# A change to a kernel

A Trainium2 kernel in raw Bass. Each change is traced through the code before it is run; then its result is given, and at the end why.

## The inputs

The reference program's inputs, by name, type and shape:

~~~text
x: float32 [100000, 16]
src: int32 [150000]
dst: int32 [150000]
L0_gnn_W1: float32 [64, 32]
L0_gnn_b1: float32 [64]
L0_gnn_W2: float32 [16, 64]
L0_gnn_b2: float32 [16]
L1_gnn_W_enc0: float32 [16, 128]
L1_gnn_b_enc0: float32 [128]
L1_gnn_W_enc1: float32 [128, 128]
L1_gnn_b_enc1: float32 [128]
L1_gnn_W_conv: float32 [128, 128]
L1_gnn_b_conv: float32 [128]
L1_gnn_ln_g: float32 [128]
L1_gnn_ln_b: float32 [128]
L1_gnn_W_dec0: float32 [128, 128]
L1_gnn_b_dec0: float32 [128]
L1_gnn_W_dec1: float32 [128, 16]
L1_gnn_b_dec1: float32 [16]
~~~

## The kernel

This version passes the check below. Parts that the changes do not touch are left out, as marked.

~~~python
import concourse.bass as bass
from concourse import mybir
from contextlib import ExitStack
F32 = mybir.dt.float32
F16 = mybir.dt.float16
I32 = mybir.dt.int32
ALU = mybir.AluOpType
ACT = mybir.ActivationFunctionType
AX = mybir.AxisListType.X
P = 128
D0 = 16
HID = 64
D = 128
TW = D0 + 2
WIDE = 56
SLOTS = 8
ET = 8
LN_EPS = 1e-5
FAR = 1 << 20
class Steps:
    def __init__(self, eng, sem):
        self.eng, self.sem, self.base, self.n, self.per = eng, sem, 0, 0, 0
# ... lines 23 to 29 left out
    def link(self, ins):
        ins.then_inc(self.sem, 1)
        self.n += 1
        self.eng.wait_ge(self.sem, self.base + self.n)
def spread(ap, n):
    return ap.unsqueeze(len(ap.shape)).to_broadcast([*ap.shape, n])
def along(ap, n):
    return ap.unsqueeze(1).to_broadcast([ap.shape[0], n, ap.shape[1]])
# ... lines 38 to 42 left out
def live_turns(eng, body, more_sb, n):
    more = eng.value_load(more_sb[0:1, 0:1], min_val=0, max_val=n - 1)
    body(0)
    if n > 1:
        with eng.Fori(1, n) as i:
            with eng.If(i <= more):
                body(i)
            eng.nop()
    return more
# ... lines 52 to 57 stand in the diff
        unit = 2 * WIDE
        self.S = -(-N // (P * unit)) * unit
        self.NP = P * self.S
        self.PAD = self.NP - 1
# ... lines 62 to 70 stand in the diff
        sb = lambda n, s, d: ctx.enter_context(nc.sbuf_tensor(n, s, d))
        sem = lambda n: ctx.enter_context(nc.semaphore(n))
        ends = sb("a_ends", [P, 2, L], I32)
        endf = sb("a_endf", [P, 2, L], F32)
        quo = sb("a_quo", [P, 2, L], F32)
        quo_i = sb("a_quo_i", [P, 2, L], I32)
# ... lines 77 to 82 left out
        base = sb("a_base", [P, 4], F32)
# ... lines 84 to 93 left out
        zero = sb("a_zero", [P, S * D0 // 4], F32)
# ... lines 95 to 97 left out
        ends_ready = sem("a_ends_ready"); ends_padded = sem("a_ends_padded"); zero_ready = sem("a_zero_ready")
        step = sem("a_step"); totals = sem("a_totals"); bases = sem("a_bases")
# ... lines 100 to 106 left out
        attr_ready = sem("a_attr_ready"); stored = sem("a_stored"); zeroed = sem("a_zeroed")
# ... lines 108 to 115 left out
        def _(sp):
            sp.wait_ge(ends_padded, 1)
            for a, v in enumerate((src, dst)):
                sp.dma_start(ends[0:full, a, :], v[0:full * L].rearrange("(p c) -> p c", c=L)).then_inc(ends_ready, 16)
                sp.dma_start(ends[full:full + 1, a, 0:rest], v[full * L:z.E].rearrange("(p c) -> p c", p=1)).then_inc(ends_ready, 16)
            sp.wait_ge(fill_ready, 1)
            sp.dma_start(T["edges"].rearrange("(p c) w -> p (c w)", p=P), fill[:, :]).then_inc(filled, 16)
            sp.wait_ge(zero_ready, 1)
            for name in ("acc_s", "acc_d"):
# ... lines 125 to 132 stand in the diff
            sp.wait_ge(items_ready, 1)
            def body(i):
                for h in range(2):
                    if not isinstance(i, int):
                        sp.wait_ge(hot_ready, i * (2 * ET) + (h - 1) * ET)
                    c = (2 * i + h) * ET
                    sp.dma_start(keyb[h][:, :, :], keys[:, bass.ds(c, ET), :]).then_inc(keyb_ready[h], 16)
                    if not isinstance(i, int):
                        sp.wait_ge(packed[h], i * (16 * ET))
                    sp.dma_start(itemb[h][:, :, :], item[:, bass.ds(c, ET), :]).then_inc(itemb_ready[h], 16)
# ... lines 143 to 152 left out
            sp.wait_ge(zeroed, 16 * 13)
        @block.gpsimd
        def _(pool):
            pool.memset(ends[:, :, :], z.PAD).then_inc(ends_padded, 1)
            pool.memset(fill[:, :], z.PAD).then_inc(fill_ready, 1)
            def scatter(h, n):
                pool.wait_ge(filled, 16)
                wait_apart(pool, itemb_ready[h], n, K["passed"])
                for j in range(ET):
                    pool.indirect_dma_start(
                        T["edges"][:, :], bass.IndirectOffsetOnAxis(ap=itemb[h][:, j, 0:1], axis=0),
                        itemb[h][:, j, 1:3], None, bounds_check=z.CAP - 1, oob_is_err=False,
                    ).then_inc(packed[h], 16)
            def body(i):
                for h in range(2):
                    scatter(h, 16 * (i + 1))
# ... lines 169 to 178 left out
        def _(dve):
            v = nc.vector
            st = Steps(dve, step)
            v.memset(zero[:, :], 0.0).then_inc(zero_ready, 1)
            v.memset(onesL[:, :], 1.0)
            st.link(v.memset(zero16[:, :], 0.0))
            dve.wait_ge(ends_ready, 64)
# ... lines 186 to 212 left out
            st.link(v.tensor_scalar(K["more"][:, :], count_i[:, 0:1], both.bit_length() - 1, None, ALU.logical_shift_right))
            v.tensor_copy(count_i[:, 1:2], K["more"][:, :]).then_inc(items_ready, 1)
            def hot(h, n, first):
                dve.wait_ge(keyb_ready[h], n)
                for j in range(ET):
                    q = j % 2
                    if not (first and h == 0 and j < 2):
                        dve.wait_ge(hot_used, hot.base + ET * h + j - 1)
                    v.tensor_scalar(hot_slot[q][:, 0, :], K["iota"][:, 0:S], keyb[h][:, j, 0:1], None, ALU.is_equal)
                    v.tensor_scalar(hot_slot[q][:, 1, :], K["iota"][:, 0:S], keyb[h][:, j, 1:2], None, ALU.is_equal)
                    v.tensor_scalar(hot_part[q][:, 0, :], K["iota"][:, 0:P], keyb[h][:, j, 2:3], None, ALU.is_equal)
                    v.tensor_scalar(hot_part[q][:, 1, :], K["iota"][:, 0:P], keyb[h][:, j, 3:4], None, ALU.is_equal)
                    last = v.tensor_scalar(hot_part[q][:, 2, :], K["iota"][:, 0:P], keyb[h][:, j, 3:4], keyb[h][:, j, 4:5], ALU.is_equal, ALU.mult)
                    last.then_inc(hot_ready, 1)
            def body(i):
                hot.base = i * (2 * ET)
                for h in range(2):
                    hot(h, 16 * (i + 1), isinstance(i, int))
# ... lines 231 to 241 left out
            v.tensor_scalar(root[:, 1, :], hist[:, 1, :], 1.0, None, ALU.add).then_inc(deg_ready, 1)
# ... lines 243 to 248 left out
            v.tensor_tensor(attr[:, :, 2:4].rearrange("p s a -> p a s"), hist[:, 0:2, :], root[:, :, :], ALU.mult).then_inc(attr_ready, 1)
        @block.tensor
        def _(pe):
# ... lines 252 to 254 left out
            t.matmul(psb[:, 1:2], K["ones"][:, :], count_f[:, 1:2], start=True, stop=True).then_inc(bases, 1)
            for j in range(6):
                t.matmul(ps[j][:, 0:half], zero16[:, :], K["iota"][:, 0:half], start=True, stop=False)
            def add(n, j):
# ... lines 259 to 265 left out
            def body(i):
                for j in range(2 * ET):
                    add(i * (2 * ET) + j + 1, j)
            turns(pe, body, TURN)
            if NB % 2:
                for j in range(ET):
                    add(TURN * 2 * ET + j + 1, j)
            for j in range(6):
                last = t.matmul(ps[j][:, 0:half], zero16[:, :], K["iota"][:, 0:half], start=False, stop=True)
            last.then_inc(hist_done, 1)
# ... lines 276 to 285 stand in the diff
        @block.gpsimd
# ... lines 287 to 293 stand in the diff
            for name in ("w_ref", "w_ref_out", "w_self_a", "w_self_b", "w_enc0"):
                last = v.memset(K[name][...], 0.0)
            last.then_inc(cleared, 1)
            v.memset(K["ones"][:, :], 1.0)
            v.memset(K["eps"][:, :], LN_EPS)
            dve.wait_ge(patterns, 1)
            v.tensor_copy(K["iota"][:, :], wide[:, :])
            v.tensor_copy(K["trash"][:, :], chan[:, :])
            v.tensor_scalar(K["ident"][:, :], diff[:, :], 0.0, None, ALU.is_equal)
            v.tensor_scalar(K["earlier"][:, :], diff[:, :], 0.0, None, ALU.is_lt)
            v.tensor_scalar(K["before"][:, :], diff[:, :], 0.0, None, ALU.is_gt).then_inc(made, 1)
        @block.sync
        def _(sp):
# ... lines 307 to 320 left out
            for j in range(SLOTS):
                rows = slice(D0 * j, D0 * (j + 1))
# ... lines 323 to 341 left out
def normalise(v, st, act_turn, x, sums, centred, square, out, width, n):
# ... lines 343 to 345 left out
    st.link(v.tensor_tensor(square, centred, centred, ALU.mult))
    v.tensor_reduce(sums[:, 2, :], square, AX, ALU.add).then_inc(act_turn[0], 1)
    st.eng.wait_ge(act_turn[1], n)
    st.link(v.reciprocal(sums[:, 3, :], sums[:, 3, :]))
    st.link(v.tensor_tensor(square, centred, spread(sums[:, 3, :], width), ALU.mult))
    return v.tensor_scalar(out, square, 0.0, None, ALU.max)
def phase_rows(nc, K, z, T):
# ... lines 353 to 359 stand in the diff
        centred = sb("b_centred", [P, W, D0], F32)
        square = sb("b_square", [P, W, D0], F32)
        sums = sb("b_sums", [P, 4, W], F32)
        loaded = [sem(f"b_loaded{h}") for h in range(2)]
        stored = [sem(f"b_stored{h}") for h in range(2)]
        step = sem("b_step"); ready = sem("b_ready"); var_ready = sem("b_var"); root_ready = sem("b_root")
# ... lines 366 to 370 left out
            def body(i):
                for h in range(2):
                    if not isinstance(i, int):
                        sp.wait_ge(ready, 2 * i + (h - 1))
                    sp.dma_start(xb[h][:, :, :], slots(T["x"], 2 * i + h)).then_inc(loaded[h], 16)
                    sp.dma_start(ab[h][:, :, :], slots(T["attr"], 2 * i + h)).then_inc(loaded[h], 16)
            turns(sp, body, TURN)
        @block.vector
        def _(dve):
            v = nc.vector
            st = Steps(dve, step)
            def body(i):
                st.begin(i)
                for h in range(2):
                    dve.wait_ge(loaded[h], 32 * i + 32)
                    if not isinstance(i, int):
                        dve.wait_ge(stored[h], 16 * i)
                    v.tensor_copy(row[h][:, :, D0:TW], ab[h][:, :, 0:2])
                    normalise(v, st, (var_ready, root_ready), xb[h][:, :, :], sums, centred[:, :, :],
                              square[:, :, :], row[h][:, :, 0:D0], D0, 2 * i + h + 1).then_inc(ready, 1)
            turns(dve, body, TURN)
        @block.scalar
        def _(act):
            def body(i):
                for h in range(2):
                    act.wait_ge(var_ready, 2 * i + h + 1)
                    nc.scalar.activation(sums[:, 3, :], sums[:, 2, :], ACT.Sqrt, bias=K["eps"][:, 0:1],
                                         scale=1.0 / D0).then_inc(root_ready, 1)
                    act.wait_ge(ready, 2 * i + h + 1)
                    act.dma_start(slots(T["rows"], 2 * i + h), row[h][:, :, :]).then_inc(stored[h], 16)
# ... lines 401 to 403 left out
def phase_reflect_edges(nc, K, z, T):
    B = ET * P
    with ExitStack() as ctx:
        sb = lambda n, s, d: ctx.enter_context(nc.sbuf_tensor(n, s, d))
        sem = lambda n: ctx.enter_context(nc.semaphore(n))
        ends = [sb(f"r_ends{h}", [P, ET, 2], I32) for h in range(2)]
        row = [sb(f"r_row{h}", [P, ET, 2, TW], F32) for h in range(2)]
        rowT = sb("r_rowT", [2 * TW, ET, P], F32)
# ... lines 412 to 421 stand in the diff
        msg = sb("r_msg", [P, ET, 2, D0], F32)
        inv = sb("r_inv", [P, ET, 2], F32)
        dot = sb("r_dot", [P, ET, 2], F32)
        coef = sb("r_coef", [P, ET], F32)
        total = [sb(f"r_total{h}", [P, 2, ET, D0], F32) for h in range(2)]
# ... lines 427 to 429 left out
        psR = ctx.enter_context(nc.psum_tensor("r_psR", [P, ET, P], F32))
        psS = ctx.enter_context(nc.psum_tensor("r_psS", [P, 2, ET, D0], F32))
        ends_ready = [sem(f"r_ends_ready{h}") for h in range(2)]
# ... lines 433 to 439 stand in the diff
        block = ctx.enter_context(nc.Block())
        rows_of = lambda t, k: t[bass.ds(k * B, B), :].rearrange("(p j) w -> p j w", j=ET)
        @block.sync
        def _(sp):
# ... lines 444 to 479 stand in the diff
            def body(i):
                for h in range(2):
                    k = 2 * i + h
                    pe.wait_ge(endf_ready, k + 1)
                    for a in range(2):
                        if not (isinstance(i, int) and h == 0 and a == 0):
                            pe.wait_ge(numbers_used, 2 * k + a)
                        for j in range(ET):
                            last = t.matmul(psR[:, j, :], endf[:, j, a:a + 1].to_broadcast([P, P]), K["ident"][:, :], start=True, stop=True)
                        last.then_inc(row_numbers, 1)
                    wait_apart(pe, rows_ready[h], (i + 1) * (32 * ET), K["passed"])
# ... lines 491 to 500 left out
                        last = t.matmul(psV[:, j, :], hid[:, j, :], K["w_ref_out"][:, :], start=True, stop=True)
                    last.then_inc(vec_ps, 1)
# ... lines 503 to 509 stand in the diff
        def _(act):
            def body(i):
                for h in range(2):
                    k = 2 * i + h
                    act.wait_ge(rowT_ps, k + 1)
                    nc.scalar.activation(rowT[:, :, :], psT[:, :, :], ACT.Copy).then_inc(rowT_ready, 1)
                    act.wait_ge(hid_ps, k + 1)
                    nc.scalar.activation(hid[:, :, :], psH[:, :, :], ACT.Relu, bias=K["b_ref"][:, 0:1]).then_inc(hid_ready, 1)
                    act.wait_ge(totals_ready, k + 1)
                    act.dma_start(rows_of(T["plan"], k), plan[h][:, :, :]).then_inc(planned[h], 16)
            more = live_turns(act, body, K["more"], z.PAIRS)
            for h in range(2):
                wait_apart(act, planned[h], more * 16 + 16, K["passed"])
        @block.vector
        def _(dve):
            v = nc.vector
            st = Steps(dve, step)
            def body(i):
                st.begin(i)
                for h in range(2):
                    k = 2 * i + h
                    dve.wait_ge(ends_ready[h], 16 * (i + 1))
                    if not isinstance(i, int):
                        dve.wait_ge(planned[h], 16 * i)
                        dve.wait_ge(added_to[0], i * (32 * ET) + (h - 1) * (16 * ET))
                        dve.wait_ge(added_to[1], i * (32 * ET) + (h - 1) * (16 * ET))
                    v.tensor_copy(endf[:, :, :], ends[h][:, :, :]).then_inc(endf_ready, 1)
# ... lines 537 to 558 stand in the diff
                    st.link(v.tensor_tensor(prod[:, :, :, :], vec[:, :, :, :], vec[:, :, :, :], ALU.mult))
                    st.link(v.tensor_reduce(inv[:, :, :], prod[:, :, :, :], AX, ALU.add))
                    st.link(v.tensor_scalar(inv[:, :, :], inv[:, :, :], 1e-24, None, ALU.max))
                    st.link(v.reciprocal(inv[:, :, :], inv[:, :, :]))
                    st.link(v.tensor_tensor(prod[:, :, :, :], vec[:, :, :, :], x, ALU.mult))
                    st.link(v.tensor_reduce(dot[:, :, :], prod[:, :, :, :], AX, ALU.add))
                    st.link(v.scalar_tensor_tensor(dot[:, :, :], dot[:, :, :], 2.0, inv[:, :, :], ALU.mult, ALU.mult))
# ... lines 566 to 573 left out
                    st.link(v.tensor_tensor(swap[:, :, :, :], swap[:, :, :, :], prod[:, :, :, :], ALU.subtract))
                    both = spread(coef[:, :], 2 * D0).rearrange("p j (a f) -> p j a f", a=2)
                    v.tensor_tensor(msg[:, :, :, :], swap[:, :, :, :], both, ALU.mult).then_inc(msg_ready, 1)
                    dve.wait_ge(sum_ps, k + 1)
                    v.tensor_copy(total[h][:, :, :, :], psS[:, :, :, :]).then_inc(totals_ready, 1)
            live_turns(dve, body, K["more"], z.PAIRS)
def phase_reflect_nodes(nc, K, z, T):
# ... lines 581 to 587 stand in the diff
        acc = [sb(f"n_acc{h}", [P, 2, W, D0], F32) for h in range(2)]
        feat = [sb(f"n_feat{h}", [P, W, D0], F32) for h in range(2)]
        hb = [sb(f"n_h{h}", [P, W, D0], F32) for h in range(2)]
# ... lines 591 to 604 left out
        step = sem("n_step"); ready = sem("n_ready"); var_ready = sem("n_var"); root_ready = sem("n_root")
# ... lines 606 to 611 left out
        def _(sp):
            def body(i):
                for h in range(2):
                    k = 2 * i + h
                    if not isinstance(i, int):
                        wait_apart(sp, stored[h], 32 * i, K["passed"])
                        wait_apart(sp, ready, 2 * i + (h - 1), K["passed"])
                    for to, name in ((row[h][:, :, :], "rows"), (xb[h][:, :, :], "x"), (ab[h][:, :, :], "attr"),
                                     (acc[h][:, 0, :, :], "acc_s"), (acc[h][:, 1, :, :], "acc_d")):
                        sp.dma_start(to, slots(T[name], k)).then_inc(loaded[h], 16)
# ... lines 622 to 652 left out
        def _(act):
            def body(i):
                for h in range(2):
# ... lines 656 to 665 left out
                    nc.scalar.activation(sums[:, 3, :], sums[:, 2, :], ACT.Sqrt, bias=K["eps"][:, 0:1], scale=1.0 / D0).then_inc(root_ready, 1)
# ... lines 667 to 673 left out
        def _(pool):
            def body(i):
                for h in range(2):
                    k = 2 * i + h
                    if not isinstance(i, int):
                        wait_apart(pool, hT_ps, 2 * i + (h - 1), K["passed"])
                    wait_apart(pool, loaded[h], 80 * (i + 1), K["passed"])
                    pool.tensor_copy(feat[h][:, :, :], row[h][:, :, 0:D0]).then_inc(packed, 1)
            turns(pool, body, TURN)
        @block.vector
        def _(dve):
# ... lines 685 to 687 left out
            def body(i):
                st.begin(i)
                for h in range(2):
# ... lines 691 to 697 left out
                    v.tensor_tensor(vec[:, :, :], psV[:, 0:W, :], along(bias, W), ALU.add).then_inc(vec_used, 1)
# ... lines 699 to 712 left out
                    for a in range(2):
                        st.link(v.tensor_tensor(y[:, :, :], y[:, :, :], acc[h][:, a, :, :], ALU.add))
                    st.link(v.scalar_tensor_tensor(xb[h][:, :, :], y[:, :, :], 0.0, xb[h][:, :, :], ALU.max, ALU.add))
                    normalise(v, st, (var_ready, root_ready), xb[h][:, :, :], sums, y[:, :, :], prod[:, :, :],
                              hb[h][:, :, :], D0, k + 1).then_inc(ready, 1)
            turns(dve, body, TURN)
def phase_encode(nc, K, z, T):
# ... lines 720 to 726 stand in the diff
        hid = [sb(f"e_hid{h}", [P, W, P], F32) for h in range(2)]
        feat = [sb(f"e_feat{h}", [P, W, D], F32) for h in range(2)]
        acc = [sb(f"e_acc{h}", [P, W, D], F32) for h in range(2)]
        psT = ctx.enter_context(nc.psum_tensor("e_psT", [P, P], F32))
        psH = ctx.enter_context(nc.psum_tensor("e_psH", [P, W, P], F32))
        psX = [ctx.enter_context(nc.psum_tensor(f"e_psX{h}", [P, W, D], F32)) for h in range(2)]
# ... lines 733 to 741 left out
            def body(i):
                for h in range(2):
                    if not isinstance(i, int):
                        sp.wait_ge(acc_ready, 2 * i + (h - 1))
                    sp.dma_start(hb[h][:, :, :], slots(T["h"], 2 * i + h)).then_inc(loaded[h], 16)
                    sp.dma_start(ab[h][:, :, :], slots(T["attr"], 2 * i + h)).then_inc(loaded[h], 16)
            turns(sp, body, TURN)
        @block.tensor
        def _(pe):
            t = nc.tensor
            def body(i):
                for h in range(2):
                    k = 2 * i + h
                    pe.wait_ge(loaded[h], 32 * (i + 1))
                    t.transpose(psT[:, :], hb[h][:, :, :].rearrange("p s f -> p (s f)"), K["ident"][:, :]).then_inc(hT_ps, 1)
# ... lines 757 to 768 left out
        def _(act):
            def body(i):
                for h in range(2):
                    k = 2 * i + h
                    act.wait_ge(hT_ps, k + 1)
                    nc.scalar.activation(hT[h][:, :], psT[:, :], ACT.Copy).then_inc(hT_ready, 1)
                    act.wait_ge(hid_ps, k + 1)
                    nc.scalar.activation(hid[h][:, :, :], psH[:, :, :], ACT.Relu, bias=K["b_enc0"][:, 0:1]).then_inc(hid_ready, 1)
                    act.wait_ge(acc_ready, k + 1)
                    act.dma_start(slots(T["feat"], k), feat[h][:, :, :]).then_inc(stored[h], 16)
                    act.dma_start(slots(T["acc"], k), acc[h][:, :, :]).then_inc(stored[h], 16)
# ... lines 780 to 783 left out
        def _(dve):
            v = nc.vector
            def body(i):
                for h in range(2):
                    k = 2 * i + h
                    dve.wait_ge(feat_ps, k + 1)
                    if not isinstance(i, int):
                        dve.wait_ge(stored[h], 32 * i)
                    v.tensor_tensor(feat[h][:, :, :], psX[h][:, :, :], along(K["b_enc1"][:, :], W), ALU.add).then_inc(feat_ready, 1)
                    dve.wait_ge(feat_ready, k + 1)
                    dve.wait_ge(loaded[h], 32 * (i + 1))
                    v.tensor_tensor(acc[h][:, :, :], feat[h][:, :, :], spread(ab[h][:, :, 3], D), ALU.mult).then_inc(acc_ready, 1)
            turns(dve, body, TURN)
def phase_spread(nc, K, z, T, layer):
    B = ET * P
    c = f"s{layer}_"
# ... lines 800 to 811 stand in the diff
        totals_ready = sem("totals_ready"); added = sem("added"); step = sem("step")
        block = ctx.enter_context(nc.Block())
# ... lines 814 to 850 stand in the diff
            def body(i):
                for h in range(2):
                    k = 2 * i + h
                    pe.wait_ge(plan_ready[h], 16 * (i + 1))
# ... lines 855 to 868 stand in the diff
        def _(dve):
            v = nc.vector
            def body(i):
                for h in range(2):
                    k = 2 * i + h
                    dve.wait_ge(numbers, k + 1)
# ... lines 875 to 881 stand in the diff
        def _(act):
            def body(i):
                for h in range(2):
                    k = 2 * i + h
                    if not isinstance(i, int):
                        act.wait_ge(added, i * (32 * ET) + (h - 1) * (16 * ET))
                    act.wait_ge(sum_ps, k + 1)
                    nc.scalar.activation(total[h][:, :, :], psS[:, :, :], ACT.Copy).then_inc(totals_ready, 1)
            live_turns(act, body, K["more"], z.PAIRS)
def phase_convolve(nc, K, z, T, layer, decode):
    S, W = z.S, SLOTS
# ... lines 893 to 899 stand in the diff
        ab = [sb(f"attr{h}", [P, W, 4], F32) for h in range(2)]
        new = [sb(f"new{h}", [P, W, D], F32) for h in range(2)]
        nacc = [sb(f"nacc{h}", [P, W, D], F32) for h in range(2)]
        accT = sb("accT", [P, W, P], F32)
        summed = sb("summed", [P, W, D], F32)
        norm = sb("norm", [P, W, D], F32)
# ... lines 906 to 910 left out
        step = sem("step"); accT_ps = sem("accT_ps"); accT_ready = sem("accT_ready"); prod_ps = sem("prod_ps")
# ... lines 912 to 926 left out
        def _(sp):
            def body(i):
                for h in range(2):
                    k = 2 * i + h
                    if not isinstance(i, int):
                        sp.wait_ge(ready, 2 * i + (h - 1))
                    sp.dma_start(acc[h][:, :, :], slots(T["acc"], k)).then_inc(loaded[h], 16)
                    sp.dma_start(feat[h][:, :, :], slots(T["feat"], k)).then_inc(loaded[h], 16)
                    sp.dma_start(ab[h][:, :, :], slots(T["attr"], k)).then_inc(loaded[h], 16)
                    if decode:
                        sp.dma_start(xb[h][:, :, :], slots(T["x"], k)).then_inc(loaded[h], 16)
# ... lines 938 to 970 left out
        def _(act):
            def body(i):
                for h in range(2):
# ... lines 974 to 977 left out
                    nc.scalar.activation(mean[:, 4, :], mean[:, 3, :], ACT.Sqrt, bias=K["eps"][:, 0:1]).then_inc(root_ready, 1)
# ... lines 979 to 986 left out
                    else:
                        act.dma_start(slots(T["feat"], k), new[h][:, :, :]).then_inc(stored[h], 16)
                        act.dma_start(slots(T["acc"], k), nacc[h][:, :, :]).then_inc(stored[h], 16)
# ... lines 990 to 993 left out
        def _(dve):
            v = nc.vector
            st = Steps(dve, step)
            def body(i):
                st.begin(i)
                for h in range(2):
# ... lines 1000 to 1005 left out
                    v.tensor_tensor(summed[:, :, :], summed[:, :, :], psY[:, :, :], ALU.add).then_inc(prod_used, 1)
# ... lines 1007 to 1016 left out
                    v.scalar_tensor_tensor(mean[:, 3, :], mean[:, 2, :], 1.0 / D, mean[:, 1, :], ALU.mult, ALU.add).then_inc(var_ready, 1)
# ... lines 1018 to 1024 left out
                    if not decode:
                        st.link(last)
                        v.tensor_tensor(nacc[h][:, :, :], new[h][:, :, :], spread(ab[h][:, :, 3], D), ALU.mult).then_inc(ready, 1)
                    else:
# ... lines 1029 to 1031 left out
                        v.tensor_tensor(ob[h][:, :, :], ob[h][:, :, :], psO[:, :, :], ALU.add).then_inc(ready, 1)
            turns(dve, body, TURN)
def phase_out(nc, z, T, out):
    with nc.semaphore("o_written") as written, nc.Block() as block:
# ... lines 1036 to 1039 left out
def gnn_kernel(nc, x, src, dst, w, out, stop=99):
    z = Shapes(x.shape[0], src.shape[0])
    T = {}
    for name, rows, width, dt in (
# ... lines 1044 to 1059 stand in the diff
            ("w_self_a", [P, SLOTS // 2, P], F32), ("w_self_b", [P, SLOTS // 2, P], F32),
            ("w_enc0", [P, SLOTS, D], F32), ("b_enc0", [P, 1], F32),
            ("w_enc1", [D, D], F32), ("b_enc1", [P, D], F32),
            ("w_conv", [D, D], F32), ("b_conv", [P, D], F32), ("ln_g", [P, D], F32), ("ln_b", [P, D], F32),
            ("w_dec0", [D, D], F32), ("b_dec0", [P, 1], F32), ("w_dec1", [D, D0], F32), ("b_dec1", [P, D0], F32),
        )}
        K["passed"] = ctx.enter_context(nc.semaphore("passed"))
# ... lines 1067 to 1102 left out
~~~

## The check

Each version is built for the chip and then run in the instruction-level simulator with its race detector on. The run must end, and the outputs must be finite and agree with the reference within bounds. A version can fail by a data race, a semaphore race, a deadlock, NaN or inf, wrong values, a read of memory that it has not written, or a refusal by the build. The simulator fills memory that was never written with NaN and refuses most reads of bytes that still belong to an earlier tile. The race detector takes semaphore waits and drains, with what follows from them, as order. Queue order serves between TensorE's matmuls and transposes, except in the row-tile case below; on another engine it does not order a compute instruction's write after an earlier compute instruction's read, whatever the distance. It also counts as data races, when nothing orders them, two engines on one PSUM bank and 32-partition quadrant, reads included; two matmuls from different row tiles of one tiling mode into one bank and quadrant; and two Pool instructions in which different Q7 cores both read or both write the same 16 partitions, the cores being counted from each operand's start partition. A wait on an engine's compute instruction covers its earlier compute instructions. Most reads of SBUF or PSUM bytes last written under another tensor's name are refused, padding included.

## Change 1, to the kernel above

~~~diff
--- before.py
+++ after.py
@@ -52,6 +52,13 @@
 def wait_apart(eng, sem, value, passed):
     eng.wait_ge(sem, value)
     eng.sem_inc(passed, 1)
+def cleared_after(nc, ctx, prefix=""):
+    made = []
+    ctx.callback(lambda: nc.clear_and_free_semaphores(made))
+    def sem(name):
+        made.append(nc.alloc_semaphore(prefix + name))
+        return made[-1]
+    return sem
 class Shapes:
     def __init__(self, N, E):
         self.N, self.E = N, E
@@ -62,9 +69,9 @@
         self.TRASH = self.NP
         self.L = -(-E // (P * ET)) * ET
         self.PAIRS = -(-E // (2 * ET * P))
-        self.CAP = self.PAIRS * 2 * ET * P
+        self.CAP = (self.PAIRS + 1) * 2 * ET * P
         assert N < self.NP and self.S % (2 * SLOTS) == 0 and self.S // 2 <= 512
-        assert self.NP + P < FAR and self.CAP < FAR
+        assert self.NP + 2 * P < FAR and self.CAP < FAR
 def phase_edges(nc, K, z, src, dst, T, x):
     S, L, half = z.S, z.L, z.S // 2
     with ExitStack() as ctx:
@@ -125,8 +132,8 @@
                 for q in range(4):
                     w = S * D0 // 4
                     sp.dma_start(T[name][0:z.NP, :].rearrange("(p s) f -> p (s f)", s=S)[:, q * w:(q + 1) * w], zero[:, :]).then_inc(zeroed, 16)
-                sp.dma_start(T[name][z.NP:z.NP + P, :], zero[:, 0:D0]).then_inc(zeroed, 16)
-            sp.dma_start(T["acc"][z.NP:z.NP + P, :], zero[:, 0:D]).then_inc(zeroed, 16)
+                sp.dma_start(T[name][z.NP:z.NP + 2 * P, :].rearrange("(p a) f -> p (a f)", a=2), zero[:, 0:2 * D0]).then_inc(zeroed, 16)
+            sp.dma_start(T["acc"][z.NP:z.NP + 2 * P, :].rearrange("(p a) f -> p (a f)", a=2), zero[:, 0:2 * D]).then_inc(zeroed, 16)
             sp.dma_start(T["x"][0:z.N, :], x[:, :]).then_inc(zeroed, 16)
             left = z.NP - z.N
             sp.dma_start(T["x"][z.N:z.NP, :].rearrange("(p c) f -> p (c f)", c=D0), zero[0:left // D0, 0:D0 * D0]).then_inc(zeroed, 16)
@@ -276,10 +283,10 @@
 def phase_constants(nc, K, z, w):
     with ExitStack() as ctx:
         sb = lambda n, s, d: ctx.enter_context(nc.sbuf_tensor(n, s, d))
-        sem = lambda n: ctx.enter_context(nc.semaphore(n))
+        sem = cleared_after(nc, ctx)
         wide = sb("c_wide", [P, max(z.S, P)], I32)
         diff = sb("c_diff", [P, P], I32)
-        chan = sb("c_chan", [P, 1], I32)
+        chan = sb("c_chan", [P, ET], I32)
         patterns = sem("c_patterns"); cleared = sem("c_cleared"); loaded = sem("c_loaded")
         made = sem("c_made")
         block = ctx.enter_context(nc.Block())
@@ -287,7 +294,7 @@
         def _(pool):
             pool.iota(wide[:, :], [[1, max(z.S, P)]], base=0, channel_multiplier=0)
             pool.iota(diff[:, :], [[1, P]], base=0, channel_multiplier=-1)
-            pool.iota(chan[:, :], [[0, 1]], base=z.TRASH, channel_multiplier=1).then_inc(patterns, 1)
+            pool.iota(chan[:, :], [[0, ET // 2], [P, 2]], base=z.TRASH, channel_multiplier=1).then_inc(patterns, 1)
         @block.vector
         def _(dve):
             v = nc.vector
@@ -353,7 +360,7 @@
     S, W = z.S, WIDE
     with ExitStack() as ctx:
         sb = lambda n, s, d: ctx.enter_context(nc.sbuf_tensor(n, s, d))
-        sem = lambda n: ctx.enter_context(nc.semaphore(n))
+        sem = cleared_after(nc, ctx)
         xb = [sb(f"b_x{h}", [P, W, D0], F32) for h in range(2)]
         ab = [sb(f"b_attr{h}", [P, W, 4], F32) for h in range(2)]
         row = [sb(f"b_row{h}", [P, W, TW], F32) for h in range(2)]
@@ -412,10 +419,13 @@
         hid = sb("r_hid", [P, ET, P], F32)
         endf = sb("r_endf", [P, ET, 2], F32)
         same = sb("r_same", [P, 2, ET, P], F32)
+        cross = sb("r_cross", [P, 2, ET // 2, P], F32)
         early = sb("r_early", [P, ET, P], F32)
+        met = sb("r_met", [P, ET // 2], F32)
         first = sb("r_first", [P, 2, ET], F32)
+        offset = sb("r_offset", [P, 2, ET], F32)
         target = [sb(f"r_target{h}", [P, 2, ET], I32) for h in range(2)]
-        plan = [sb(f"r_plan{h}", [P, ET, 4], F32) for h in range(2)]
+        plan = [sb(f"r_plan{h}", [P, ET, 3], F32) for h in range(2)]
         vec = sb("r_vec", [P, ET, 2, D0], F32)
         prod = sb("r_prod", [P, ET, 2, D0], F32)
         swap = sb("r_swap", [P, ET, 2, D0], F32)
@@ -433,7 +443,7 @@
         rows_ready = [sem(f"r_rows_ready{h}") for h in range(2)]
         planned = [sem(f"r_planned{h}") for h in range(2)]
         added_to = [sem(f"r_added_to{a}") for a in range(2)]
-        step = sem("r_step"); endf_ready = sem("r_endf_ready"); row_numbers = sem("r_row_numbers")
+        step = sem("r_step"); ends_used = sem("r_ends_used"); endf_ready = sem("r_endf_ready"); row_numbers = sem("r_row_numbers")
         numbers_used = sem("r_numbers_used"); rowT_ps = sem("r_rowT_ps"); rowT_ready = sem("r_rowT_ready")
         hid_ps = sem("r_hid_ps"); hid_ready = sem("r_hid_ready"); vec_ps = sem("r_vec_ps")
         msg_ready = sem("r_msg_ready"); sum_ps = sem("r_sum_ps"); totals_ready = sem("r_totals_ready")
@@ -444,36 +454,46 @@
             def body(i):
                 for h in range(2):
                     if not isinstance(i, int):
-                        sp.wait_ge(totals_ready, 2 * i + (h - 1))
+                        sp.wait_ge(ends_used, 2 * i + (h - 1))
                     sp.dma_start(ends[h][:, :, :], rows_of(T["edges"], 2 * i + h)).then_inc(ends_ready[h], 16)
             live_turns(sp, body, K["more"], z.PAIRS)
         @block.gpsimd
         def _(pool):
-            def gather(h, n):
-                wait_apart(pool, ends_ready[h], n, K["passed"])
+            def gather(h, j):
+                for a in range(2):
+                    pool.indirect_dma_start(row[h][:, j, a, :], None, T["rows"][:, :],
+                                            bass.IndirectOffsetOnAxis(ap=ends[h][:, j, a:a + 1], axis=0)
+                                            ).then_inc(rows_ready[h], 16)
+            def scatter(h, j, a):
+                pool.indirect_dma_start((T["acc_s"], T["acc_d"])[a][:, :],
+                                        bass.IndirectOffsetOnAxis(ap=target[h][:, a, j:j + 1], axis=0),
+                                        total[h][:, a, j, :], None, compute_op=ALU.add).then_inc(added_to[a], 16)
+            def turn(i, h, ahead):
+                k = 2 * i + h
+                wait_apart(pool, totals_ready, k + 1, K["passed"])
+                if ahead:
+                    wait_apart(pool, ends_ready[h], 16 * i + 32, K["passed"])
+                for u in range(ET // 2):
+                    for a in range(2):
+                        for j in (2 * u, 2 * u + 1):
+                            scatter(h, j, a)
+                    if ahead:
+                        gather(h, 2 * u)
+                        gather(h, 2 * u + 1)
+                    for a in range(2):
+                        wait_apart(pool, added_to[a], k * (16 * ET) + 32 * (u + 1), K["passed"])
+            more = pool.value_load(K["more"][0:1, 0:1], min_val=0, max_val=z.PAIRS - 1)
+            for h in range(2):
+                pool.wait_ge(ends_ready[h], 16)
                 for j in range(ET):
-                    for a in range(2):
-                        pool.indirect_dma_start(row[h][:, j, a, :], None, T["rows"][:, :],
-                                                bass.IndirectOffsetOnAxis(ap=ends[h][:, j, a:a + 1], axis=0)
-                                                ).then_inc(rows_ready[h], 16)
-            def scatter(h, n, k):
-                wait_apart(pool, totals_ready, n, K["passed"])
-                for j in range(ET):
-                    for a, acc in enumerate((T["acc_s"], T["acc_d"])):
-                        pool.indirect_dma_start(acc[:, :], bass.IndirectOffsetOnAxis(ap=target[h][:, a, j:j + 1], axis=0),
-                                                total[h][:, a, j, :], None, compute_op=ALU.add
-                                                ).then_inc(added_to[a], 16)
-                        if a == 1:
-                            for b in range(2):
-                                wait_apart(pool, added_to[b], k * (16 * ET) + 16 * (j + 1), K["passed"])
-            def body(i):
-                gather(0, 16 * (i + 1))
-                if not isinstance(i, int):
-                    scatter(1, 2 * i, 2 * i + (-1))
-                gather(1, 16 * (i + 1))
-                scatter(0, 2 * i + 1, 2 * i)
-            more = live_turns(pool, body, K["more"], z.PAIRS)
-            scatter(1, more * 2 + 2, more * 2 + 1)
+                    gather(h, j)
+            with pool.Fori(0, z.PAIRS - 1) as i:
+                with pool.If(i < more):
+                    for h in range(2):
+                        turn(i, h, True)
+                pool.nop()
+            for h in range(2):
+                turn(more, h, False)
         @block.tensor
         def _(pe):
             t = nc.tensor
@@ -503,7 +523,9 @@
                     pe.wait_ge(msg_ready, k + 1)
                     for a in range(2):
                         for j in range(ET):
-                            last = t.matmul(psS[:, a, j, :], same[:, a, j, :], msg[:, j, a, :], start=True, stop=True)
+                            last = t.matmul(psS[:, a, j, :], same[:, a, j, :], msg[:, j, a, :], start=True, stop=j % 2 == 1)
+                            if j % 2 == 0:
+                                last = t.matmul(psS[:, a, j, :], cross[:, a, j // 2, :], msg[:, j + 1, a, :], start=False, stop=True)
                     last.then_inc(sum_ps, 1)
             live_turns(pe, body, K["more"], z.PAIRS)
         @block.scalar
@@ -537,22 +559,29 @@
                     dve.wait_ge(endf_ready, k + 1)
                     for a in range(2):
                         dve.wait_ge(row_numbers, 2 * k + a + 1)
-                        v.tensor_tensor(same[:, a, :, :], psR[:, :, :], spread(endf[:, :, a], P), ALU.is_equal).then_inc(numbers_used, 1)
+                        v.tensor_tensor(same[:, a, :, :], psR[:, :, :], spread(endf[:, :, a], P), ALU.is_equal)
+                        even = psR[:, :, :].rearrange("p (u q) n -> p u q n", q=2)[:, :, 0, :]
+                        odd = endf[:, :, :].rearrange("p (u q) a -> p u q a", q=2)[:, :, 1, a]
+                        v.tensor_tensor(cross[:, a, :, :], even, spread(odd, P), ALU.is_equal).then_inc(numbers_used, 1)
                         dve.wait_ge(numbers_used, 2 * k + a + 1)
                         st.link(v.tensor_tensor(early[:, :, :], same[:, a, :, :], along(K["earlier"][:, :], ET), ALU.mult))
+                        v.tensor_reduce(met[:, :], cross[:, a, :, :], AX, ALU.max)
                         st.link(v.tensor_reduce(first[:, a, :], early[:, :, :], AX, ALU.max))
+                        late = first[:, a, :].rearrange("p (u q) -> p u q", q=2)[:, :, 1]
+                        st.link(v.tensor_tensor(late, late, met[:, :], ALU.max))
                     st.link(v.tensor_scalar(first[:, :, :], first[:, :, :], -1.0, 1.0, ALU.mult, ALU.add))
                     endt = endf[:, :, :].rearrange("p j a -> p a j")
-                    st.link(v.scalar_tensor_tensor(first[:, :, :], endt, K["trash"][:, 0:1], first[:, :, :], ALU.subtract, ALU.mult))
-                    st.link(v.tensor_scalar(first[:, :, :], first[:, :, :], K["trash"][:, 0:1], None, ALU.add))
-                    v.tensor_copy(target[h][:, :, :], first[:, :, :])
-                    v.tensor_copy(plan[h][:, :, 0].bitcast(I32), ends[h][:, :, 0])
-                    v.tensor_copy(plan[h][:, :, 1].bitcast(I32), first[:, 1, :])
-                    v.tensor_copy(plan[h][:, :, 2], endf[:, :, 1])
+                    trash = along(K["trash"][:, :], 2)
+                    st.link(v.tensor_tensor(offset[:, :, :], endt, trash, ALU.subtract))
+                    st.link(v.tensor_tensor(offset[:, :, :], offset[:, :, :], first[:, :, :], ALU.mult))
+                    st.link(v.tensor_tensor(offset[:, :, :], offset[:, :, :], trash, ALU.add))
+                    v.tensor_copy(target[h][:, :, :], offset[:, :, :])
+                    v.tensor_copy(plan[h][:, :, 0].bitcast(I32), offset[:, 1, :])
+                    v.tensor_copy(plan[h][:, :, 1], endf[:, :, 1])
                     dve.wait_ge(rows_ready[h], (i + 1) * (32 * ET))
                     x = row[h][:, :, :, 0:D0]
-                    v.tensor_tensor(plan[h][:, :, 3], row[h][:, :, 0, D0 + 1], row[h][:, :, 1, D0 + 1], ALU.mult)
-                    v.tensor_tensor(coef[:, :], row[h][:, :, 0, D0], row[h][:, :, 1, D0], ALU.mult)
+                    v.tensor_tensor(plan[h][:, :, 2], row[h][:, :, 0, D0 + 1], row[h][:, :, 1, D0 + 1], ALU.mult)
+                    v.tensor_tensor(coef[:, :], row[h][:, :, 0, D0], row[h][:, :, 1, D0], ALU.mult).then_inc(ends_used, 1)
                     dve.wait_ge(vec_ps, k + 1)
                     bias = along(K["b_ref_out"][:, :], ET).rearrange("p j (a f) -> p j a f", a=2)
                     st.link(v.tensor_tensor(vec[:, :, :, :], psV[:, :, :].rearrange("p j (a f) -> p j a f", a=2), bias, ALU.add))
@@ -581,7 +610,7 @@
     S, W, G = z.S, WIDE, WIDE // SLOTS
     with ExitStack() as ctx:
         sb = lambda n, s, d: ctx.enter_context(nc.sbuf_tensor(n, s, d))
-        sem = lambda n: ctx.enter_context(nc.semaphore(n))
+        sem = cleared_after(nc, ctx)
         xb = [sb(f"n_x{h}", [P, W, D0], F32) for h in range(2)]
         ab = [sb(f"n_attr{h}", [P, W, 4], F32) for h in range(2)]
         row = [sb(f"n_row{h}", [P, W, TW], F32) for h in range(2)]
@@ -720,7 +749,7 @@
     S, W = z.S, SLOTS
     with ExitStack() as ctx:
         sb = lambda n, s, d: ctx.enter_context(nc.sbuf_tensor(n, s, d))
-        sem = lambda n: ctx.enter_context(nc.semaphore(n))
+        sem = cleared_after(nc, ctx)
         hb = [sb(f"e_h{h}", [P, W, D0], F32) for h in range(2)]
         ab = [sb(f"e_attr{h}", [P, W, 4], F32) for h in range(2)]
         hT = [sb(f"e_hT{h}", [P, P], F32) for h in range(2)]
@@ -800,12 +829,15 @@
     with ExitStack() as ctx:
         sb = lambda n, s, d: ctx.enter_context(nc.sbuf_tensor(c + n, s, d))
         sem = lambda n: ctx.enter_context(nc.semaphore(c + n))
-        plan = [sb(f"plan{h}", [P, ET, 4], F32) for h in range(2)]
+        ends = [sb(f"ends{h}", [P, ET, 2], I32) for h in range(2)]
+        plan = [sb(f"plan{h}", [P, ET, 3], F32) for h in range(2)]
         row = [sb(f"row{h}", [P, ET, D], F32) for h in range(2)]
         same = sb("same", [P, ET, P], F32)
+        cross = sb("cross", [P, ET // 2, P], F32)
         total = [sb(f"total{h}", [P, ET, D], F32) for h in range(2)]
         psR = ctx.enter_context(nc.psum_tensor(c + "psR", [P, ET, P], F32))
         psS = ctx.enter_context(nc.psum_tensor(c + "psS", [P, ET, D], F32))
+        ends_ready = [sem(f"ends_ready{h}") for h in range(2)]
         plan_ready = [sem(f"plan_ready{h}") for h in range(2)]
         rows_ready = [sem(f"rows_ready{h}") for h in range(2)]
         numbers = sem("numbers"); same_ready = sem("same_ready"); sum_ps = sem("sum_ps")
@@ -814,37 +846,54 @@
         rows_of = lambda t, k: t[bass.ds(k * B, B), :].rearrange("(p j) w -> p j w", j=ET)
         @block.sync
         def _(sp):
-            def body(i):
-                for h in range(2):
-                    if not isinstance(i, int):
-                        sp.wait_ge(added, i * (32 * ET) + (h - 1) * (16 * ET))
+            def load_ends(i, h):
+                sp.dma_start(ends[h][:, :, :], rows_of(T["edges"], 2 * i + h)).then_inc(ends_ready[h], 16)
+            def body(i):
+                if isinstance(i, int):
+                    load_ends(0, 0)
+                    load_ends(0, 1)
+                for h in range(2):
+                    if not isinstance(i, int):
+                        wait_apart(sp, added, i * (32 * ET) + (h - 1) * (16 * ET), K["passed"])
                     sp.dma_start(plan[h][:, :, :], rows_of(T["plan"], 2 * i + h)).then_inc(plan_ready[h], 16)
-            live_turns(sp, body, K["more"], z.PAIRS)
+                    wait_apart(sp, rows_ready[h], i * (16 * ET) + 16 * ET, K["passed"])
+                    load_ends(i + 1, h)
+            more = live_turns(sp, body, K["more"], z.PAIRS)
+            for h in range(2):
+                wait_apart(sp, ends_ready[h], more * 16 + 32, K["passed"])
         @block.gpsimd
         def _(pool):
-            def gather(h, n, m):
-                if m is not None:
-                    pool.wait_ge(sum_ps, m)
-                wait_apart(pool, plan_ready[h], n, K["passed"])
+            def gather(h, j):
+                pool.indirect_dma_start(row[h][:, j, :], None, T["feat"][:, :],
+                                        bass.IndirectOffsetOnAxis(ap=ends[h][:, j, 0:1], axis=0)
+                                        ).then_inc(rows_ready[h], 16)
+            def scatter(h, j):
+                pool.indirect_dma_start(T["acc"][:, :], bass.IndirectOffsetOnAxis(ap=plan[h][:, j, 0:1].bitcast(I32), axis=0),
+                                        total[h][:, j, :], None, compute_op=ALU.add).then_inc(added, 16)
+            def turn(i, h, ahead):
+                k = 2 * i + h
+                wait_apart(pool, totals_ready, k + 1, K["passed"])
+                if ahead:
+                    wait_apart(pool, ends_ready[h], 16 * i + 32, K["passed"])
+                for u in range(ET // 2):
+                    scatter(h, 2 * u)
+                    scatter(h, 2 * u + 1)
+                    if ahead:
+                        gather(h, 2 * u)
+                        gather(h, 2 * u + 1)
+                    wait_apart(pool, added, k * (16 * ET) + 32 * (u + 1), K["passed"])
+            more = pool.value_load(K["more"][0:1, 0:1], min_val=0, max_val=z.PAIRS - 1)
+            for h in range(2):
+                pool.wait_ge(ends_ready[h], 16)
                 for j in range(ET):
-                    pool.indirect_dma_start(row[h][:, j, :], None, T["feat"][:, :],
-                                            bass.IndirectOffsetOnAxis(ap=plan[h][:, j, 0:1].bitcast(I32), axis=0)
-                                            ).then_inc(rows_ready[h], 16)
-            def scatter(h, n, k):
-                wait_apart(pool, totals_ready, n, K["passed"])
-                for j in range(ET):
-                    pool.indirect_dma_start(T["acc"][:, :], bass.IndirectOffsetOnAxis(ap=plan[h][:, j, 1:2].bitcast(I32), axis=0),
-                                            total[h][:, j, :], None, compute_op=ALU.add).then_inc(added, 16)
-                    wait_apart(pool, added, k * (16 * ET) + 16 * (j + 1), K["passed"])
-            def body(i):
-                first = isinstance(i, int)
-                gather(0, 16 * (i + 1), None if first else 2 * i + (-1))
-                if not first:
-                    scatter(1, 2 * i, 2 * i + (-1))
-                gather(1, 16 * (i + 1), None if first else 2 * i)
-                scatter(0, 2 * i + 1, 2 * i)
-            more = live_turns(pool, body, K["more"], z.PAIRS)
-            scatter(1, more * 2 + 2, more * 2 + 1)
+                    gather(h, j)
+            with pool.Fori(0, z.PAIRS - 1) as i:
+                with pool.If(i < more):
+                    for h in range(2):
+                        turn(i, h, True)
+                pool.nop()
+            for h in range(2):
+                turn(more, h, False)
         @block.tensor
         def _(pe):
             t = nc.tensor
@@ -855,14 +904,16 @@
                     if not (isinstance(i, int) and h == 0):
                         pe.wait_ge(same_ready, k)
                     for j in range(ET):
-                        last = t.matmul(psR[:, j, :], plan[h][:, j, 2:3].to_broadcast([P, P]), K["ident"][:, :], start=True, stop=True)
+                        last = t.matmul(psR[:, j, :], plan[h][:, j, 1:2].to_broadcast([P, P]), K["ident"][:, :], start=True, stop=True)
                     last.then_inc(numbers, 1)
                     pe.wait_ge(same_ready, k + 1)
                     pe.wait_ge(rows_ready[h], (i + 1) * (16 * ET))
                     if not (isinstance(i, int) and h == 0):
                         pe.wait_ge(totals_ready, k)
                     for j in range(ET):
-                        last = t.matmul(psS[:, j, :], same[:, j, :], row[h][:, j, :], start=True, stop=True)
+                        last = t.matmul(psS[:, j, :], same[:, j, :], row[h][:, j, :], start=True, stop=j % 2 == 1)
+                        if j % 2 == 0:
+                            last = t.matmul(psS[:, j, :], cross[:, j // 2, :], row[h][:, j + 1, :], start=False, stop=True)
                     last.then_inc(sum_ps, 1)
             live_turns(pe, body, K["more"], z.PAIRS)
         @block.vector
@@ -875,7 +926,9 @@
                     if not (isinstance(i, int) and h == 0):
                         dve.wait_ge(sum_ps, k)
                     for j in range(ET):
-                        last = v.tensor_scalar(same[:, j, :], psR[:, j, :], plan[h][:, j, 2:3], plan[h][:, j, 3:4], ALU.is_equal, ALU.mult)
+                        last = v.tensor_scalar(same[:, j, :], psR[:, j, :], plan[h][:, j, 1:2], plan[h][:, j, 2:3], ALU.is_equal, ALU.mult)
+                        if j % 2:
+                            last = v.tensor_scalar(cross[:, j // 2, :], psR[:, j - 1, :], plan[h][:, j, 1:2], plan[h][:, j, 2:3], ALU.is_equal, ALU.mult)
                     last.then_inc(same_ready, 1)
             live_turns(dve, body, K["more"], z.PAIRS)
         @block.scalar
@@ -893,7 +946,7 @@
     c = f"v{layer}_"
     with ExitStack() as ctx:
         sb = lambda n, s, d: ctx.enter_context(nc.sbuf_tensor(c + n, s, d))
-        sem = lambda n: ctx.enter_context(nc.semaphore(c + n))
+        sem = cleared_after(nc, ctx, c)
         ps = lambda n, s: ctx.enter_context(nc.psum_tensor(c + n, s, F32))
         feat = [sb(f"feat{h}", [P, W, D], F32) for h in range(2)]
         acc = [sb(f"acc{h}", [P, W, D], F32) for h in range(2)]
@@ -1044,16 +1097,16 @@
         ("x", z.NP, D0, F32), ("h", z.NP, D0, F32), ("out", z.NP, D0, F32),
         ("attr", z.NP, 4, F32),
         ("rows", z.NP, TW, F32),
-        ("acc_s", z.NP + P, D0, F32), ("acc_d", z.NP + P, D0, F32),
+        ("acc_s", z.NP + 2 * P, D0, F32), ("acc_d", z.NP + 2 * P, D0, F32),
         ("edges", z.CAP, 2, I32),
-        ("plan", z.CAP, 4, F32),
-        ("feat", z.NP, D, F32), ("acc", z.NP + P, D, F32),
+        ("plan", z.CAP, 3, F32),
+        ("feat", z.NP, D, F32), ("acc", z.NP + 2 * P, D, F32),
     ):
         T[name] = nc.dram_tensor("scratch_" + name, [rows, width], dt).ap()
     with ExitStack() as ctx:
         K = {name: ctx.enter_context(nc.sbuf_tensor("k_" + name, shape, dt)) for name, shape, dt in (
             ("iota", [P, max(z.S, P)], F16), ("ident", [P, P], F32), ("earlier", [P, P], F32),
-            ("before", [P, P], F32), ("ones", [P, P], F32), ("trash", [P, 1], F32), ("eps", [P, 1], F32),
+            ("before", [P, P], F32), ("ones", [P, P], F32), ("trash", [P, ET], F32), ("eps", [P, 1], F32),
             ("more", [P, 1], I32),
             ("w_ref", [64, P], F32), ("b_ref", [P, 1], F32),
             ("w_ref_out", [P, 2 * D0], F32), ("b_ref_out", [P, 2 * D0], F32),
~~~

### Trace

1. Hunks in order.
- `cleared_after`: semaphores from `alloc_semaphore`, cleared and freed by an exit callback.
- `CAP` grows by one pair; the `FAR` assert covers `2 * P` trash rows.
- Edge phase: trash rows `NP..NP+2P` of `acc_s`, `acc_d`, `acc` are zeroed.
- Constants: `chan` and `trash` become `[P, ET]`, with a new iota pattern.
- Reflect edges: `cross`, `met`, `offset`, `ends_used`, `plan` width 3, pairwise scatters, gathers ahead, extra matmuls.
- Rows, nodes, encode, convolve: `cleared_after` only.
- Spread: `ends`, `ends_ready`, `cross`, a new SP and Pool schedule, extra matmuls.
- DRAM shapes for `acc*` and `plan`.

2. Zeroing. Each DMA writes 2P rows as `[128, 2*D0]` or `[128, 2*D]`. `S` is a multiple of 112, so `zero` has at least 448 columns, and 256 are needed. The count is 2*(4+1)+1+2 = 13, which matches `sp.wait_ge(zeroed, 16 * 13)`. Closed.

3. Trash values. `[[0, ET // 2], [P, 2]]` gives eight values per partition: even columns TRASH+p, odd columns TRASH+P+p. The highest is NP+255, inside the NP+2P rows. The operand is `[P, 8]` and the pattern has 4*2 elements. The copy to `trash` follows `patterns` and precedes `made`.

4. Can two scatters of a pair, now in flight together, touch one row? `psR[p,j,n]` is `endf[n,j]`. `cross[p,u,n]` marks odd edge p equal to even edge n, and `met` is its maximum. `late` becomes the maximum of "earlier equal in the odd column" and `met`, so the later inversion leaves the odd edge a real target only if no even edge has that end. Within a column, `earlier` leaves one real target per end. All others get distinct trash rows. Real ends stop at PAD = NP-1, below TRASH. The DMA page of the Trainium skill warns that an accumulate beside another access to the same bytes loses additions; these rows are disjoint, and pairs are separated by `k * (16 * ET) + 32 * (u + 1)`. For k=0 that is 32, 64, 96, 128; for k=1, 160 to 256. Each `a` gets two DMAs of 16 per `u`, so every value is a full count. The first phase already has eight scatters into `T["edges"]` outstanding with no wait between them.

5. Do the totals agree? For even j, `same` matmuls column j with start=True, then `cross[:, a, j // 2, :]` adds `msg[:, j + 1, a, :]` with start=False. Contraction is over the odd edge and the output row is the even edge, the owner. The odd total holds odd edges only, as needed when no even edge met it. The two matmuls are adjacent, so no other start clears the bits between them, which is the hazard the PSUM page of the Trainium skill gives. `psS` is 256 fp32 in reflect; in spread each 128-column output sits inside one bank. In spread, `cross` carries the odd edge's weight `plan[h][:, j, 2:3]`, as it must.

6. DVE hazards in reflect. `same` lost its increment, but `cross` carries `numbers_used` and the next wait covers both, so `early` and `met` read finished data and PE may rewrite `psR`. `met` is covered by the link on `first`, then read by `late`, which is linked before the next `met` write. The three `offset` steps are linked; its readers are followed by many links before the next turn writes it. `same` and `cross` are rewritten only after the previous `sum_ps` wait. Each new `tensor_tensor` has at most one PSUM input, and SBUF inputs all start at partition 0. Shapes: `even` `[P,4,128]`, `odd` spread to the same, `late` `[P,4]`, `trash` spread to `[P,2,8]`. All agree.

7. Is `ends[h]` reloaded too early in reflect? SP for k=2i+h waits `ends_used` at k-1, meaning turn k-2. That increment sits on `coef`, after the `rows_ready[h]` wait, so the gathers reading `ends[h]` have landed, and after the DVE copy. `plan` no longer reads `ends`. Closed by `.then_inc(ends_used, 1)`.

8. Pool in reflect. Initial gathers wait 16 on each `ends_ready[h]`. `turn(0,0,True)` waits `totals_ready` 1, then `ends_ready[0]` 32; that load needs `ends_used` 1, which comes before `totals_ready` 1. Gathers for k=2 raise `rows_ready[0]` from 256 to 512, as DVE and PE ask for i=1. At i=more-1 the gathers are for `more`, loaded by SP; the final turns gather nothing. Old readers of `row[h]` finished before `totals_ready` k+1. `target` and `total` are reused only after `added_to` reaches (k-1)*128. No cycle appears.

9. Spread, first trips. SP loads `ends` 0 and 1, plan 0, waits `rows_ready[0]` 128 from the initial gathers, loads `ends` for k=2, and does the same for h=1. Pool `turn(0,0)` needs `totals_ready` 1 (plan 0 and row 0) and `ends_ready[0]` 32; both come. SP body(1) waits `added` 128, loads plan 2, then waits `rows_ready[0]` 256, raised by `turn(0,0)`. A middle turn i needs `ends_ready[h]` 16i+32, issued in SP body(i), which waits only for gather i from the previous turn and for older scatters. No circular wait.

10. Spread, last trip. SP also loads `ends` for pair more+1: at most rows up to (2*PAIRS+2)*B, exactly `CAP`. The final wait `more * 16 + 32` equals (more+2) loads of 16. Were the extra rows written? The fill covers all of `T["edges"]`; the declaration of `fill` is left out. These indices are never gathered with.

11. Spread reuse. `plan[h]` is rewritten after `added` (k-1)*128, which follows `totals_ready`, hence PE and DVE reads and the scatter offsets. `row[h]` is rewritten after `totals_ready` k+1, hence after PE. The SP wait on `rows_ready[h]` precedes the load that permits the next increments. `same` and `cross` wait for `sum_ps` k. `plan` has three columns everywhere: target, number, weight; the bitcast keeps four bytes.

12. Is the clear ordered? The callback is registered before the Block enters the stack, so it runs after the Block has closed. DMA semaphores in these phases have end waits partly in left-out lines, and whether a barrier stands between the clear and the next phase's increments is in the builder or the left-out tail. The printed lines do not show a race, but this remains the open point.

13. Space grows by about 4.2 KiB in reflect and 2.2 KiB in spread, with no total printed. The final turns run after the loop `Fori(0, z.PAIRS - 1)`.

14. The riskiest new access is the pair of accumulating scatters in flight together. It closes on `v.tensor_tensor(late, late, met[:, :], ALU.max)` with the two trash blocks. Every count balances and no certain fault was found; residual doubt lies in the semaphore clears and the left-out `fill`. The forecast is a pass.

Verdict before the run: it passes the check (chance of passing: 73 in 100).

### Result

The version failed with a semaphore race.

~~~text
SemaphoreRace: SP (I-139) waits for semaphore $102 a_ends_padded >= 1 but is not ordered after Pool (I-134) (cleared it to 0), which can make it false again: on hardware the wait may pass before that, after it, or never.
~~~

## Trying a fix

The message says that SP's wait I-139 on `a_ends_padded` (semaphore $102) is not ordered after Pool's I-134, which cleared $102 to 0. Step 12 left this point open. In `phase_constants` the change takes the semaphores from `cleared_after`; its callback runs after the Block has closed, clears `made` and frees the numbers. $102 was likely one of them. `phase_edges` then gets it, and SP starts with `sp.wait_ge(ends_padded, 1)`. Pool's clear and its later increment are in one queue, but nothing makes SP wait for the clear. The repair has to order every later wait and increment on a reused number after the clear. A barrier of all engines, registered before the clearing callback, runs after it. Placed in the helper, it serves the rows, nodes, encode and convolve phases too, with one barrier for a whole phase's semaphores.

~~~diff
--- before.py
+++ after.py
@@ -55,4 +55,5 @@
 def cleared_after(nc, ctx, prefix=""):
     made = []
+    ctx.callback(lambda: nc.all_engine_barrier())
     ctx.callback(lambda: nc.clear_and_free_semaphores(made))
     def sem(name):
~~~

Exit callbacks run last registered first, so the clear comes first and the barrier follows; SP's wait on `a_ends_padded` then comes after Pool's clear. The same holds at the end of all five phases that use the helper. No count and no tile changes. The main risks are a semaphore still in use when the clear runs, and a fault in the reflect or spread schedules that this early failure hid. The recounted waits there make a pass likelier than not. Chance of passing: 77 in 100.

The patched version passed the check.

The run bears out that the missing order after the clear was the fault. The barrier cures it, and the edge phase now starts behind Pool's clear. It makes the other engines wait for Pool's clear at the ends of the five phases that use `cleared_after`; their grouped clear stays. That `$102` belonged to `phase_constants` was a guess, marked likely; the lines that call the phases are left out. No run tested the other four phases' barriers alone, and the patched version was not run on a chip.

## Why change 1 failed

The rule comes from the message: a wait must be ordered with a clear that can make it false again, and here SP's wait has to come after the clear. Pool's own order puts its clear ahead of its `memset` of `ends`, whose increment the wait is for, but SP can test the number before the clear. Before the change these semaphores came from `nc.semaphore`, and that version passed; how that context orders its release is not printed.

A chip could be harmed (not run). The Trainium skill's architecture page says that engines synchronise only through semaphores. A leftover count of 1 or more would let SP load `ends` before the memset, which could then overwrite edges with `z.PAD`. Where another engine increments a reused number, a late clear could erase the increment and hang.

The trace in hindsight. Step 12 went wrong. It placed the callback correctly after the Block, then wrote "The printed lines do not show a race" and left the barrier to the builder or the left-out tail. The printed callback holds only `nc.clear_and_free_semaphores(made)`. The word "free" means that numbers return for reuse, and SP's first line in the edge phase is a wait, `sp.wait_ge(ends_padded, 1)`. Asking what orders that wait after the clear finds no printed line. The step looked at the end of the cleared phase and at increments, not at the next phase's waits, and step 14 counted the gap as residual doubt. In the patched version a barrier follows the clear.

Step 13's sums are slightly high. Reflect grows by 4096 + 16 + 64 - 64 = 4112 bytes per partition, about 4.0 KiB; spread by 2048 + 128 - 64 = 2112 bytes, about 2.1 KiB. Neither affects the result.

To carry over. When a change clears and frees semaphores between phases, look for what orders every later wait and increment on a reused number after the clear. A barrier after the clear does this, and so does any chain of waits that leads from the clear to that use. Trace it on every engine other than the one that clears.
